# A change to a kernel

A Trainium2 kernel in Tile for eight cores. Each change is traced through the code before it is run; then its result is given, and at the end why.

## The inputs

From the reference program:

~~~python
kernel_name = 'mk_audio_tower_d1_tok_audfeat512_r4_d92cd5'
~~~

The reference program's inputs, by name, type and shape, before any split over the cores:

~~~text
x: bfloat16 [16, 750, 128]
L0_tok_W1: bfloat16 [128, 512]
L0_tok_b1: bfloat16 [512]
L0_tok_W2: bfloat16 [512, 512]
L0_tok_b2: bfloat16 [512]
L0_tok_W3: bfloat16 [512, 1]
L0_tok_b3: bfloat16 [1]
L0_attn_gamma: bfloat16 [128]
L0_attn_beta: bfloat16 [128]
L0_attn_wq1: bfloat16 [512, 128]
L0_attn_wqd: bfloat16 [512, 3]
L0_attn_wk1: bfloat16 [512, 128]
L0_attn_wkd: bfloat16 [512, 3]
L0_attn_wv1: bfloat16 [512, 128]
L0_attn_wvd: bfloat16 [512, 3]
L0_attn_wout: bfloat16 [128, 512]
L0_ffn_gate_w: bfloat16 [128, 16]
L0_ffn_w1: bfloat16 [16, 128, 512]
L0_ffn_b1: bfloat16 [16, 512]
L0_ffn_w2: bfloat16 [16, 512, 128]
L0_ffn_b2: bfloat16 [16, 128]
L0_ffn_sw1: bfloat16 [128, 512]
L0_ffn_sb1: bfloat16 [512]
L0_ffn_sw2: bfloat16 [512, 128]
L0_ffn_sb2: bfloat16 [128]
~~~

## The kernel

This version passes the check below.

~~~python
import math
import numpy as np
import concourse.bass as bass
import concourse.tile as tile
from concourse import mybir
from concourse.kernels.custom_comms.mesh import tile_mesh_alltoall_device
from concourse.replica_groups import PhysicalAddress, get_dma_mask_from_physical, logical_to_physical_core_id
F32 = mybir.dt.float32
F16 = mybir.dt.float16
I32 = mybir.dt.int32
BF16 = mybir.dt.bfloat16
ALU = mybir.AluOpType
ACT = mybir.ActivationFunctionType
AX = mybir.AxisListType
P = 125
GROUPS = [list(range(8))]
EPS = 1e-5
K = 15
NIT = 5
OFF = [0, 125, 375]
POFF = [0, 375, 625]
def input_shard_spec():
    return {"x": (("core_a", "core_b", "hbm"), None, None)}
def _bf16(a):
    import ml_dtypes
    return np.ascontiguousarray(np.asarray(a, np.float32).astype(ml_dtypes.bfloat16))
def kernel(tc, ins, outs):
    nc = tc.nc
    out = outs[0]
    V, S, G, T = nc.vector, nc.scalar, nc.gpsimd, nc.tensor
    def inl(name, arr):
        return nc.inline_tensor(arr, name=name)
    c_ident = inl("c_ident", _bf16(np.eye(128)))
    c_ident16 = inl("c_ident16", np.eye(128).astype(np.float16))
    c_f32 = np.zeros((P, 2 * P + 375 + 1), np.float32)
    c_f32[:, 0:P] = np.triu(np.ones((P, P)), 1)
    c_f32[:, P:2 * P] = 1.0
    c_f32[:, 2 * P:2 * P + 375] = -np.arange(375)
    c_f32[:, 2 * P + 375] = -0.5
    c_f32 = inl("c_f32", c_f32)
    slopes = [2.0 ** -(i + 1) for i in range(8)]
    j = np.arange(375)
    sel = np.zeros((128, 4, 375), np.float32)
    for par in range(2):
        for hh in range(4):
            sl = slopes[2 * hh + par]
            b = 64 * par
            sel[b + hh, hh] = 1.0
            sel[b + 4 + hh, hh] = 1.0
            sel[b + 8, hh] = sl
            sel[b + 9, hh] = sl
            sel[b + 10, hh] = sl * (j // 128 * 128)
            sel[b + 11, hh] = sl * (j % 128)
    c_sel = inl("c_sel", _bf16(sel))
    mc = np.zeros((P, 3, 128), np.float32)
    for ic in range(3):
        i = ic * P + np.arange(P)
        for b in (0, 64):
            mc[:, ic, b + 8] = -(i // 128 * 128)
            mc[:, ic, b + 9] = -(i % 128)
            mc[:, ic, b + 10] = 1
            mc[:, ic, b + 11] = 1
    c_m = inl("c_m", _bf16(mc))
    cm4 = np.zeros((128, 4, P), np.float32)
    g, a = np.arange(64)[:, None], np.arange(P)[None, :]
    for b in (0, 64):
        cm4[b:b + 64, 0] = (a // 2 == g)
        cm4[b:b + 64, 1] = np.where(a < 2 * g, -1e30, 0.0)
        cm4[b:b + 64, 2] = (a == 2 * g + 1)
        cm4[b:b + 64, 3] = np.where(a == 2 * g, -1e30, 0.0)
    c_mask = inl("c_mask", _bf16(cm4))
    steps_k = np.concatenate([np.repeat((np.arange(K) + 1) * 2.0 ** (-5 * i), 48) for i in range(NIT)])
    c_k = inl("c_k", _bf16(np.broadcast_to(np.concatenate([np.ones(P), steps_k]), (P, P + 48 * K * NIT))))
    pm = np.zeros((P, 3, 3, P), np.float32)
    for t in range(375):
        pm[t % P, t // P, t % 3, t // 3] = 1.0
    c_perm = inl("c_perm", pm.astype(np.float16))
    c_iota = inl("c_iota", np.broadcast_to(np.arange(64) + 512.0, (P, 64)).astype(np.float16))
    c_tri = inl("c_tri", _bf16(np.triu(np.ones((P, P)), 1) + 512.0 * np.eye(P)))
    bs = np.zeros((128, 2), np.float32)
    bs[:64, 0] = 1.0
    bs[64:, 1] = 1.0
    c_bs = inl("c_bs", np.tile(bs, (1, 3)))
    with tc.tile_pool(name="cst", bufs=1) as cst, tc.tile_pool(name="work", bufs=2) as wk, \
            tc.tile_pool(name="att", bufs=2) as at, \
            tc.tile_pool(name="ps", bufs=4, space=bass.MemoryType.PSUM) as ps, \
            tc.tile_pool(name="ps2", bufs=2, space=bass.MemoryType.PSUM) as ps2:
        def p1(shape, dt=F32):
            return ps.tile(shape, dt, name="p1", tag="p1")
        def p2(shape, dt=F32):
            return ps2.tile(shape, dt, name="p2", tag="p2")
        def row(ap):
            flat = ap[:] if len(ap.shape) == 1 else ap[:, :].flatten()
            return flat.rearrange("(r c) -> r c", c=128)
        tk_cm = tc.tile_pool(name="tok", bufs=1)
        tk = tk_cm.__enter__()
        rows_a = cst.tile([12, 128], BF16, name="rows_a")
        nc.scalar.dma_start(out=rows_a[0:4, :], in_=row(ins["L0_tok_b1"]))
        x_sb = cst.tile([P, 2, 6, 128], BF16, name="x_sb")
        nc.sync.dma_start(out=x_sb[:, 0], in_=ins["x"][0].rearrange("(p k) c -> p k c", k=6))
        nc.scalar.dma_start(out=rows_a[4:8, :], in_=row(ins["L0_tok_b2"]))
        ident = cst.tile([128, 128], BF16, name="ident")
        nc.sync.dma_start(out=ident[:], in_=c_ident[:, :])
        nc.scalar.dma_start(out=rows_a[8:12, :], in_=row(ins["L0_tok_W3"]))
        w1t = cst.tile([128, 512], BF16, name="w1t")
        nc.sync.dma_start(out=w1t[:], in_=ins["L0_tok_W1"][:, :])
        one1 = wk.tile([1, 8], F32, name="one1", bufs=1)
        V.memset(one1[:], 0.0)
        S.activation(one1[:], one1[:], ACT.Gelu)
        nc.sync.dma_start(out=x_sb[:, 1], in_=ins["x"][1].rearrange("(p k) c -> p k c", k=6))
        w2t = cst.tile([128, 4, 512], BF16, name="w2t")
        nc.sync.dma_start(out=w2t[:], in_=ins["L0_tok_W2"][:, :].rearrange("(k p) d -> p k d", p=128))
        wq_n, wd_n = [], []
        ident16 = cst.tile([128, 128], F16, name="ident16")
        for t in "qkv":
            w = cst.tile([128, 4, 128], BF16, name=f"w{t}n")
            nc.sync.dma_start(out=w[:], in_=ins[f"L0_attn_w{t}1"][:, :].rearrange("(k p) c -> p k c", p=128))
            wq_n.append(w)
            d = tk.tile([128, 512, 3], BF16, name=f"w{t}dn")
            nc.sync.dma_start(out=d[:].rearrange("p d c -> p (d c)"), in_=ins[f"L0_attn_w{t}d"][:, :].flatten()
                              .rearrange("(a f) -> a f", a=1).broadcast_to((128, 1536)))
            wd_n.append(d)
            if t == "q":
                nc.sync.dma_start(out=ident16[:], in_=c_ident16[:, :])
        b3 = cst.tile([P, 1], BF16, name="b3")
        nc.sync.dma_start(out=b3[:], in_=ins["L0_tok_b3"][:].rearrange("(a b) -> a b", a=1).broadcast_to((P, 1)))
        cf = cst.tile([P, 2 * P + 376], F32, name="cf")
        nc.sync.dma_start(out=cf[:], in_=c_f32[:, :])
        stri, ones, negio, mhalf = cf[:, 0:P], cf[:, P:2 * P], cf[:, 2 * P:2 * P + 375], cf[:, 2 * P + 375:2 * P + 376]
        rows_b = cst.tile([70, 128], BF16, name="rows_b")
        r = 0
        where = {}
        for key in ("L0_attn_gamma", "L0_attn_beta", "L0_ffn_sb1", "L0_ffn_b1"):
            n = math.prod(ins[key].shape) // 128
            nc.sync.dma_start(out=rows_b[r:r + n, :], in_=row(ins[key]))
            where[key] = 12 + r
            r += n
        wo_n = cst.tile([128, 512], BF16, name="wo_n")
        nc.sync.dma_start(out=wo_n[:], in_=ins["L0_attn_wout"][:, :])
        selt = cst.tile([128, 4, 375], BF16, name="selt")
        nc.sync.dma_start(out=selt[:], in_=c_sel[:, :, :])
        cmask = cst.tile([128, 4, P], BF16, name="cmask")
        nc.sync.dma_start(out=cmask[:], in_=c_mask[:, :, :])
        Mt = [cst.tile([P, 3, 128], BF16, name=f"Mt{b}") for b in range(2)]
        for b in range(2):
            nc.sync.dma_start(out=Mt[b][:], in_=c_m[:, :, :])
        gw = cst.tile([128, 16], BF16, name="gw")
        nc.sync.dma_start(out=gw[:], in_=ins["L0_ffn_gate_w"][:, :])
        sw1 = cst.tile([128, 512], BF16, name="sw1")
        nc.sync.dma_start(out=sw1[:], in_=ins["L0_ffn_sw1"][:, :])
        sw2 = cst.tile([128, 4, 128], BF16, name="sw2")
        nc.sync.dma_start(out=sw2[:], in_=ins["L0_ffn_sw2"][:, :].rearrange("(k p) c -> p k c", p=128))
        bb2 = cst.tile([17, 128], BF16, name="bb2")
        nc.sync.dma_start(out=bb2[0:16, :], in_=ins["L0_ffn_b2"][:, :])
        nc.sync.dma_start(out=bb2[16:17, :], in_=ins["L0_ffn_sb2"][:].rearrange("(a b) -> a b", a=1))
        kio = cst.tile([P, P + 48 * K], BF16, name="kio")
        nc.sync.dma_start(out=kio[:], in_=c_k[:, 0:P + 48 * K])
        onesb = kio[:, 0:P]
        perm = cst.tile([P, 3, 3, P], F16, name="perm")
        nc.sync.dma_start(out=perm[:], in_=c_perm[:, :, :, :])
        iotaX = cst.tile([P, 64], F16, name="iotaX")
        nc.sync.dma_start(out=iotaX[:], in_=c_iota[:, :])
        tri = cst.tile([P, P], BF16, name="tri")
        nc.sync.dma_start(out=tri[:], in_=c_tri[:, :])
        bsel = cst.tile([128, 3, 2], F32, name="bsel")
        nc.sync.dma_start(out=bsel[:].rearrange("p n b -> p (n b)"), in_=c_bs[:, :])
        idp = cst.tile([P, 3, 4, P + 8], F16, name="idp")
        cols = cst.tile([128, 82], F32, name="cols")
        w3c = cst.tile([128, 4], BF16, name="w3c")
        where["L0_tok_b1"], where["L0_tok_b2"] = 0, 4
        def cols_a():
            pc = p1([128, 12], BF16)
            T.transpose(pc[:], rows_a[:], ident[:12, :12])
            V.tensor_copy(cols[:, 0:12], pc[:])
            V.tensor_copy(w3c[:], pc[:, 8:12])
        def cols_b():
            pc = p1([128, 70], BF16)
            T.transpose(pc[:], rows_b[:], ident[:70, :70])
            V.tensor_copy(cols[:, 12:82], pc[:])
        def col(key, i):
            r0 = where[key]
            return cols[:, r0 + i:r0 + i + 1]
        D = tk.tile([P, 3, 375], F32, name="D")
        for ic in range(3):
            G.iota(D[:, ic, :], pattern=[[1, 375]], base=-ic * P, channel_multiplier=-1, allow_small_or_imprecise_dtypes=True)
            G.affine_select(D[:, ic, :], D[:, ic, :], pattern=[[-1, 375]], compare_op=ALU.is_ge, fill=-3.0e38,
                            base=ic * P, channel_multiplier=1)
        tab = cst.tile([P, 8, 750], F32, name="tab")
        for h in range(8):
            for ic in range(3):
                w = (ic + 1) * P
                G.tensor_scalar(tab[:, h, OFF[ic]:OFF[ic] + w], D[:, ic, 0:w], slopes[h], 1.0, ALU.mult, ALU.mult)
        for n in range(3):
            G.tensor_copy(idp[:, n, :, 0:P], ident16[:P, :P].unsqueeze(1).broadcast_to((P, 4, P)))
        xT = tk.tile([128, 2, 6, P], BF16, name="xT")
        xneg = tk.tile([P, 2, 6, 128], BF16, name="xneg")
        h1 = tk.tile([128, 4, 1500], F16, name="h1")
        h2 = tk.tile([128, 4, 1500], F16, name="h2")
        xTf = xT[:].rearrange("p b k c -> p (b k c)")
        def transp_x(b):
            pt = p2([128, 2, 1024], BF16)
            for k in range(6):
                T.transpose(pt[:, k // 3, (k % 3) * 128:(k % 3) * 128 + P], x_sb[:, b, k, :], ident[:P, :P])
            for h in range(2):
                V.tensor_copy(xT[:, b, 3 * h:3 * h + 3, :], pt[:, h, 0:384].rearrange("p (k c) -> p k c", c=128)[:, :, 0:P])
            V.tensor_scalar(xneg[:, b], x_sb[:, b], -1.0, None, ALU.mult)
        def layer1(b, d):
            pm = p2([128, 2, 512])
            for q in range(2):
                T.matmul(pm[:, q, 0:375], w1t[:, d * 128:(d + 1) * 128], xTf[:, b * 750 + q * 375: b * 750 + q * 375 + 375])
            S.activation(h1[:, d, b * 750:(b + 1) * 750].rearrange("p (q c) -> p q c", q=2), pm[:, :, 0:375], ACT.Gelu,
                         bias=col("L0_tok_b1", d))
        def layer2(b, d):
            pm = p2([128, 2, 512])
            for k in range(4):
                for q in range(2):
                    T.matmul(pm[:, q, 0:375], w2t[:, k, d * 128:(d + 1) * 128],
                             h1[:, k, b * 750 + q * 375: b * 750 + q * 375 + 375], start=(k == 0), stop=(k == 3))
            S.activation(h2[:, d, b * 750:(b + 1) * 750].rearrange("p (q c) -> p q c", q=2), pm[:, :, 0:375], ACT.Gelu,
                         bias=col("L0_tok_b2", d))
        pzs = {}
        def zpart(b, d):
            if d == 0:
                pzs[b] = p1([P, 6])
            for k in range(6):
                T.matmul(pzs[b][:, k:k + 1], h2[:, d, b * 750 + k * P: b * 750 + (k + 1) * P], w3c[:, d:d + 1],
                         start=(d == 0 and k == 0), stop=(d == 3), skip_group_check=True)
        wT = {t: cst.tile([128, 3, 512], F16, name=f"wT{t}") for t in "qkv"}
        woT = cst.tile([128, 4, 128], BF16, name="woT")
        def fold():
            for ti, t in enumerate("qkv"):
                pt = p1([128, 512], BF16)
                for k in range(4):
                    T.transpose(pt[:, k * 128:(k + 1) * 128], wq_n[ti][:, k, :], ident[:])
                yield
                for tap in range(3):
                    V.scalar_tensor_tensor(wT[t][:, tap, :], pt[:], 0.125 if t == "q" else 1.0, wd_n[ti][:, :, tap], ALU.mult, ALU.mult)
                    yield
            pt = p1([128, 512], BF16)
            for k in range(4):
                T.transpose(pt[:, k * 128:(k + 1) * 128], wo_n[:, k * 128:(k + 1) * 128], ident[:])
            V.tensor_copy(woT[:].rearrange("p k c -> p (k c)"), pt[:])
            yield
        b3h = cst.tile([P, 1], F32, name="b3h")
        V.tensor_scalar(b3h[:], b3[:], 0.5, None, ALU.mult)
        h0 = cst.tile([P, 2, 3, 128], F32, name="h0")
        xnT = cst.tile([128, 2, 377], F16, name="xnT")
        V.memset(xnT[:, :, 0:2], 0.0)
        mv = cst.tile([P, 2, 3, 2], F32, name="mv")
        rstd = cst.tile([P, 2, 3], F32, name="rstd")
        vv = cst.tile([P, 2, 3], F32, name="vv")
        def rsqrt_b(b, mul, add):
            V.tensor_scalar(vv[:, b], mv[:, b, :, 1], mul, add, ALU.mult, ALU.add)
            G.tensor_tensor(rstd[:, b], vv[:, b], mhalf.broadcast_to((P, 3)), ALU.pow)
        def resample(b):
            pz = pzs[b]
            imp = wk.tile([P, 6], F32, name="imp")
            S.activation(imp[:], pz[:], ACT.Tanh, bias=b3h[:], scale=0.5)
            if b:
                S.activation(one1[:], one1[:], ACT.Exp)
            V.tensor_scalar(imp[:], imp[:], 0.5, 0.5 + 1e-5, ALU.mult, ALU.add)
            rs = wk.tile([P, 1], F32, name="rs")
            V.reduce_sum(rs[:], imp[:], axis=AX.X)
            pp = p1([P, 2])
            T.matmul(pp[:, 0:1], stri, rs[:])
            T.matmul(pp[:, 1:2], ones, rs[:])
            cs = wk.tile([P, 7], F32, name="cs")
            V.tensor_copy(cs[:, 0:1], pp[:, 0:1])
            V.tensor_tensor_scan(cs[:, 1:7], ones[:, 0:6], imp[:], cs[:, 0:1], ALU.mult, ALU.add)
            sc = wk.tile([P, 1], F32, name="sc")
            V.reciprocal(sc[:], pp[:, 1:2])
            V.tensor_scalar(cs[:], cs[:], sc[:], 375.0, ALU.mult, ALU.mult)
            us, Cs = [], []
            for k in range(7):
                u = tk.tile([P, 375], F16, name="u", bufs=7)
                V.tensor_scalar(u[:], negio, cs[:, k:k + 1], 1.0, ALU.add, ALU.min)
                us.append(u)
                if not b:
                    Cs.append(tk.tile([P, 375], F16, name="C", bufs=7))
                    (S.activation(Cs[k][:], u[:], ACT.Relu) if k % 2 else V.tensor_scalar(Cs[k][:], u[:], 0.0, None, ALU.max))
            yield
            if b:
                for k in range(7):
                    Cs.append(tk.tile([P, 375], F16, name="C", bufs=7))
                    S.activation(Cs[k][:], us[k][:], ACT.Relu)
                    if k in (2, 4):
                        yield
                yield
            px = p1([P, 3, 128])
            first = True
            for k in range(7):
                for n in range(3):
                    cc = Cs[k][:, n * P:(n + 1) * P]
                    if k > 0:
                        T.matmul(px[:, n, :], cc, x_sb[:, b, k - 1, :], start=first, stop=(k == 6), skip_group_check=True)
                        first = False
                    if k < 6:
                        T.matmul(px[:, n, :], cc, xneg[:, b, k, :], start=first, stop=False, skip_group_check=True)
                        first = False
                yield
            (S.copy if b else V.tensor_copy)(h0[:, b], px[:])
            if b:
                yield
            for n in range(3):
                st = wk.tile([P, 6], F32, name="st")
                V.bn_stats(st[:], h0[:, b, n, :])
                V.bn_aggr(mv[:, b, n, :], st[:])
            rsqrt_b(b, 1.0 + EPS, EPS * EPS + EPS)
            yield
            for n in range(3):
                xn = wk.tile([P, 128], F16, name="xn")
                V.tensor_scalar(xn[:], h0[:, b, n, :], mv[:, b, n, 0:1], rstd[:, b, n:n + 1], ALU.subtract, ALU.mult)
                pt = p1([128, P], F16)
                T.transpose(pt[:], xn[:], ident16[:P, :P])
                o = xnT[:, b, 2 + n * P:2 + (n + 1) * P]
                if b:
                    S.activation(o, pt[:], ACT.Identity, bias=col("L0_attn_beta", 0), scale=col("L0_attn_gamma", 0))
                else:
                    V.tensor_scalar(o, pt[:], col("L0_attn_gamma", 0), col("L0_attn_beta", 0), ALU.mult, ALU.add)
                yield
        def steps(g, n=1):
            for _ in range(n):
                next(g, None)
        def drain(*gs):
            gs = list(gs)
            while gs:
                for g in list(gs):
                    try:
                        next(g)
                    except StopIteration:
                        gs.remove(g)
        zw = wk.tile([128, 512], BF16, name="zw", bufs=1)
        V.memset(zw[:], 0.0)
        def warm(n, w=512):
            pw = p2([128, 2, 512])
            for i in range(n):
                T.matmul(pw[:, i % 2, 0:w], zw[:, 0:128], zw[:, 0:w])
        warm(8)
        fo = fold()
        transp_x(0)
        cols_a()
        for d in range(4):
            layer1(0, d)
            if d == 1:
                transp_x(1)
        for d in range(4):
            layer2(0, d)
            steps(fo, 2)
            if d:
                zpart(0, d - 1)
        layer1(1, 0)
        zpart(0, 3)
        rs0 = resample(0)
        steps(rs0)
        cols_b()
        for d in range(1, 4):
            layer1(1, d)
            steps(fo, 2)
        steps(rs0, 2)
        for d in range(4):
            layer2(1, d)
            if d:
                zpart(1, d - 1)
            steps(rs0, 3)
        drain(rs0)
        zpart(1, 3)
        drain(fo)
        warm(8)
        h3 = cst.tile([P, 2, 3, 128], F32, name="h3")
        qks, vts, PTs, Rs = {}, {}, {}, {}
        def qkv(b):
            qk = at.tile([128, 2, 4, 375], F16, name="qk", tag="qk")
            qks[b] = qk
            for d in range(4):
                for ti, t in enumerate("qk"):
                    pm = p1([128, 375])
                    for tap in range(3):
                        T.matmul(pm[:], wT[t][:, tap, d * 128:(d + 1) * 128], xnT[:, b, tap:tap + 375],
                                 start=(tap == 0), stop=(tap == 2))
                    S.copy(qk[:, ti, d, :], pm[:])
                    yield
            vt = at.tile([P, 3, 8, 65], F16, name="vt")
            vts[b] = vt
            V.memset(vt[:, :, :, 64:65], 1.0)
            for jc in range(3):
                pm = p1([P, 512])
                for tap in range(3):
                    T.matmul(pm[:], xnT[:, b, tap + jc * P: tap + (jc + 1) * P], wT["v"][:, tap, :],
                             start=(tap == 0), stop=(tap == 2))
                S.copy(vt[:, jc, :, 0:64], pm[:].rearrange("p (h c) -> p h c", c=64))
                yield
        def smax(b):
            qk = qks[b]
            mx = wk.tile([P, 3, 8], F32, name="mxs")
            for hp in range(4):
                for ic in range(3):
                    w = (ic + 1) * P
                    if b:
                        pss = [p1([P, w])[:] for _ in range(2)]
                    else:
                        pair = p2([P, 2, 512])
                        pss = [pair[:, par, 0:w] for par in range(2)]
                    for par in range(2):
                        sl = slice(64 * par, 64 * par + 64)
                        T.matmul(pss[par], qk[sl, 0, hp, ic * P:(ic + 1) * P], qk[sl, 1, hp, 0:w])
                    for par in range(2):
                        h = 2 * hp + par
                        junk = at.tile([P, 375], F32, name="junk")
                        V.tensor_tensor_reduce(junk[:, 0:w], pss[par], tab[:, h, OFF[ic]:OFF[ic] + w], scale=1.0,
                                               scalar=-3.0e38, op0=ALU.add, op1=ALU.max, accum_out=mx[:, ic, h:h + 1])
                    yield
            R = at.tile([128, 375], BF16, name="R")
            Rs[b] = R
            for par in range(2):
                lo = Mt[b][:, :, 64 * par:64 * par + 4]
                V.tensor_scalar(lo, mx[:, :, par::2], -1.0, None, ALU.mult)
                V.scalar_tensor_tensor(Mt[b][:, :, 64 * par + 4:64 * par + 8], mx[:, :, par::2], -1.0, lo, ALU.mult, ALU.subtract)
            yield
            for ic in range(3):
                pt = p1([128, P], BF16)
                T.transpose(pt[:], Mt[b][:, ic, :], ident[:P, :P])
                V.tensor_copy(R[:, ic * P:(ic + 1) * P], pt[:])
            yield
        def expo(b):
            qk, R = qks[b], Rs[b]
            PT = at.tile([P, 8, 750], F16, name="PT", tag="PT")
            PTs[b] = PT
            sls = [slice(0, 64), slice(64, 128)]
            for hp in range(4):
                for blk in ((0,), (1, 2)):
                    pm = p2([P, 2, 512])
                    for jc in blk:
                        i0 = jc * P
                        w = 375 - i0
                        o = POFF[jc] - POFF[blk[0]]
                        for par in range(2):
                            T.matmul(pm[:, par, o:o + w], qk[sls[par], 1, hp, i0:i0 + P], qk[sls[par], 0, hp, i0:375],
                                     start=(jc < 2), stop=False, skip_group_check=True)
                        for par in range(2):
                            T.matmul(pm[:, par, o:o + w], selt[sls[par], hp, i0:i0 + P], R[sls[par], i0:375], start=False, stop=False,
                                     skip_group_check=True)
                        for m in range(2):
                            for par in range(2):
                                T.matmul(pm[:, par, o:o + P], cmask[sls[par], 2 * m, :], cmask[sls[par], 2 * m + 1, :], start=False,
                                         stop=(m == 1), skip_group_check=True)
                    S.activation(PT[:, 2 * hp:2 * hp + 2, POFF[blk[0]]:POFF[blk[0]] + 375], pm[:, :, 0:375], ACT.Exp)
                    yield
        ons, oTs = {}, {}
        def heads(b, ic, a):
            PT, vt = PTs[b], vts[b]
            if a == 0:
                ons[b, ic] = wk.tile([P, 8, 64], F16, name="on", bufs=4)
            on = ons[b, ic]
            po = p1([P, 4, 65])
            for hh in range(4):
                h = 4 * a + hh
                for jc in range(ic + 1):
                    o = POFF[jc] + (ic - jc) * P
                    T.matmul(po[:, hh, :], PT[:, h, o:o + P], vt[:, jc, h, :], start=(jc == 0), stop=(jc == ic))
            rc = wk.tile([P, 4], F32, name="rc", bufs=3)
            V.reciprocal(rc[:], po[:, :, 64])
            V.tensor_tensor(on[:, 4 * a:4 * a + 4, :], po[:, :, 0:64], rc[:].unsqueeze(2).broadcast_to((P, 4, 64)), ALU.mult)
        def tail(b, ic):
            onf = ons[b, ic][:].rearrange("p h c -> p (h c)")
            pt = p1([128, 4, 128], F16)
            for k in range(4):
                T.transpose(pt[:, k, 0:P], onf[:, k * 128:(k + 1) * 128], ident16[:P, :P])
            oT = wk.tile([128, 4, P], F16, name="oT", bufs=3)
            oTs[b, ic] = oT
            S.copy(oT[:], pt[:, :, 0:P])
        def project(b, ic):
            pr = p1([P, 128])
            for k in range(4):
                T.matmul(pr[:], oTs[b, ic][:, k, :], woT[:, k, :], start=(k == 0), stop=(k == 3))
            yield
            V.tensor_tensor(h3[:, b, ic, :], pr[:], h0[:, b, ic, :], ALU.add)
            yield
            st = wk.tile([P, 6], F32, name="st")
            V.bn_stats(st[:], h3[:, b, ic, :])
            yield
            V.bn_aggr(mv[:, b, ic, :], st[:])
            yield
            V.tensor_scalar(vv[:, b, ic:ic + 1], mv[:, b, ic, 1:2], 1.0, EPS, ALU.mult, ALU.add)
            G.tensor_tensor(rstd[:, b, ic:ic + 1], vv[:, b, ic:ic + 1], mhalf, ALU.pow)
            G.tensor_copy(h316[:, b, ic, :], h3[:, b, ic, :])
            yield
        def proj(b, ic):
            drain(project(b, ic))
        def gate(b, ic):
            c = 3 * b + ic
            V.tensor_scalar(x3[:, c, :], h3[:, b, ic, :], mv[:, b, ic, 0:1], rstd[:, b, ic:ic + 1], ALU.subtract, ALU.mult)
            yield
            pt = p1([128, P], F16)
            T.transpose(pt[:], x3[:, c, :], ident16[:P, :P])
            S.copy(x3T[:, c * P:(c + 1) * P], pt[:])
            yield
            pl = p1([P, 16])
            last["logit"] = T.matmul(pl[:], x3T[:, c * P:(c + 1) * P], gwn[:])
            V.tensor_reduce(nmx[:, c:c + 1], pl[:], AX.X, ALU.min)
            last["exp"] = S.activation(ex[:, c, :], pl[:], ACT.Exp, bias=nmx[:, c:c + 1], scale=-1.0, accum_out=sm[:, c:c + 1])
            yield
        def finish(b):
            bs = slice(3 * b, 3 * b + 3)
            E_ = V if b else G
            V.reciprocal(rsm[:, bs], sm[:, bs])
            E_.tensor_tensor(prob[:, bs], ex[:, bs], rsm[:, bs].unsqueeze(2).broadcast_to((P, 3, 16)), ALU.mult)
            E_.tensor_scalar(key[:P].rearrange("p e c -> p c e")[:, bs], prob[:, bs], 2.0 ** 20, 2.0 ** 20 - 1, ALU.mult, ALU.min)
            for n in range(3):
                G.tensor_copy(idp[:, n, :, P + b::2], prob[:, 3 * b + n].rearrange("p (g j) -> p g j", g=4))
        h316 = cst.tile([P, 2, 3, 128], F16, name="h316")
        x3T = cst.tile([128, 750], F16, name="x3T")
        x3 = cst.tile([P, 6, 128], F16, name="x3")
        gwn = cst.tile([128, 16], BF16, name="gwn")
        V.tensor_scalar(gwn[:], gw[:], -1.0, None, ALU.mult)
        nmx = cst.tile([P, 6], F32, name="nmx")
        ex = cst.tile([P, 6, 16], F32, name="ex")
        sm = cst.tile([P, 6], F32, name="sm")
        rsm = cst.tile([P, 6], F32, name="rsm")
        prob = cst.tile([P, 6, 16], F32, name="prob")
        key = cst.tile([128, 16, 6], I32, name="key")
        V.memset(key[:], 0)
        last = {}
        ordered = tc.manual_schedule(engines={mybir.EngineType.PE, mybir.EngineType.DVE, mybir.EngineType.Activation})
        ordered.__enter__()
        rs1, q0, s0, q1, s1 = resample(1), qkv(0), smax(0), qkv(1), smax(1)
        def run(text):
            gens = {"r": rs1, "q": q0, "s": s0, "Q": q1, "S": s1}
            for ch in text:
                if ch in gens:
                    steps(gens[ch])
        run("r qq r qq r ss r rrr q ss rrrr qr ss r qq ss q rrr ss qq ss")
        tk_cm.__exit__(None, None, None)
        mo_cm = tc.tile_pool(name="moe", bufs=1)
        mo = mo_cm.__enter__()
        ew1 = mo.tile([128, 16, 512], BF16, name="ew1")
        ew2 = mo.tile([128, 16, 4, 128], BF16, name="ew2")
        for e4 in range(4):
            sl = slice(4 * e4, 4 * e4 + 4)
            nc.sync.dma_start(out=ew1[:, sl], in_=ins["L0_ffn_w1"][sl].rearrange("e c h -> c e h"))
            nc.sync.dma_start(out=ew2[:, sl].rearrange("p e k c -> p (e k) c"),
                              in_=ins["L0_ffn_w2"][sl].rearrange("e (k p) c -> p (e k) c", p=128))
        run("QQ s QQ s Q")
        e0, e1 = expo(0), expo(1)
        for ch in "eSeSQSeSQSeSQSeSQSeSQeSQeSSS":
            if ch == "e":
                steps(e0)
            else:
                run(ch)
        drain(e0, q1)
        gs = {(b, ic): gate(b, ic) for b in range(2) for ic in range(3)}
        E = lambda: steps(e1)
        H, R, J, N = heads, tail, proj, lambda b, ic: steps(gs[b, ic], 2)
        H(0, 0, 0)
        drain(s1)
        ordered.__exit__(None, None, None)
        N = lambda b, ic: steps(gs[b, ic])
        E(); H(0, 0, 1); E(); H(0, 1, 0); E(); H(0, 1, 1); R(0, 0); E(); H(0, 2, 0); J(0, 0); R(0, 1); E()
        H(0, 2, 1); J(0, 1); N(0, 0); E(); H(1, 0, 0); R(0, 2); N(0, 0); N(0, 1); E(); H(1, 1, 0); J(0, 2); N(0, 0); N(0, 1)
        N(0, 2)
        tail_order = tc.manual_schedule(engines={mybir.EngineType.PE, mybir.EngineType.DVE, mybir.EngineType.Activation})
        tail_order.__enter__()
        E(); H(1, 2, 0); H(1, 0, 1); N(0, 1); N(0, 2); warm(2, 256); H(1, 1, 1); R(1, 0); H(1, 2, 1); N(0, 2); warm(1); R(1, 1)
        a, b, c = project(1, 0), project(1, 1), project(1, 2)
        steps(a); R(1, 2); steps(a, 4); steps(b); warm(1); steps(c); warm(2)
        for g in (b, b, c, b, c, b, c):
            steps(g)
        N(1, 0); steps(c); N(1, 0); warm(1); N(1, 1); N(1, 1); warm(1); N(1, 0); N(1, 2); N(1, 2); warm(1); N(1, 1); finish(0); N(1, 2)
        warm(4)
        finish(1)
        tail_order.__exit__(None, None, None)
        drain(e1)
        allk = cst.tile([128, 8, 12], I32, name="allk")
        tile_mesh_alltoall_device(tc, allk[:], key[:].rearrange("p (s e) c -> p s (e c)", s=8), replica_groups=GROUPS)
        def hidden_part(hT, w, bias_cols, d):
            pm = p2([128, 2, 512])
            for q in range(2):
                T.matmul(pm[:, q, 0:375], w[:, d * 128:(d + 1) * 128], x3T[:, q * 375:(q + 1) * 375])
            S.activation(hT[:, d, :].rearrange("p (q c) -> p q c", q=2), pm[:, :, 0:375], ACT.Gelu_apprx_tanh, bias=bias_cols(d))
        def hidden(w, bias_cols, dt):
            hT = at.tile([128, 4, 750], dt, name="hT", tag="PT")
            for d in range(4):
                hidden_part(hT, w, bias_cols, d)
            return hT
        def shared():
            hT = at.tile([128, 4, 750], BF16, name="hT", tag="PT")
            for d in range(4):
                hidden_part(hT, sw1[:], lambda d: col("L0_ffn_sb1", d), d)
                if d:
                    yield
            warm(3)
            yield
            yield
            accs.append(p2([P, 2, 512]))
            acc = accs[0]
            for b in range(2):
                for n in range(3):
                    o = acc[:, b, n * 128:(n + 1) * 128]
                    for k in range(4):
                        T.matmul(o, hT[:, k, b * 375 + n:(b + 1) * 375:3], sw2[:, k, :], start=(n == 0 and k == 0), stop=False,
                                 skip_group_check=True)
                    for m in range(3):
                        T.matmul(o, perm[:, m, n, :], h316[:, b, m, :], start=False, stop=False, skip_group_check=True)
                    yield
        kts = [kio[:, P:]]
        for i in range(0, NIT - 1, 2):
            kt = at.tile([P, 2, 48 * K], BF16, name="kt", tag="vt")
            nc.sync.dma_start(out=kt[:], in_=c_k[:, P + 48 * K * (i + 1):P + 48 * K * (i + 3)].rearrange("p (a c) -> p a c", a=2))
            kts += [kt[:, 0], kt[:, 1]]
        accs = []
        sh = shared()
        with tc.issue_after(last["exp"].ins):
            steps(sh, 1)
        mk = cst.tile([128, 8, 12], BF16, name="mk")
        V.memset(mk[:], 0.0)
        unit = cst.tile([P, NIT, K], F32, name="unit")
        for i in range(NIT):
            G.memset(unit[:, i], -2.0 ** (-5 * i))
        dig0 = cst.tile([P, 2, 48], BF16, name="dig0")
        di0 = cst.tile([P, 2, 48], I32, name="di0")
        di = cst.tile([P, NIT - 1, 96], I32, name="di")
        dig = cst.tile([P, NIT - 1, 96], BF16, name="dig")
        search = tc.manual_schedule(engines={mybir.EngineType.PE, mybir.EngineType.DVE})
        search.__enter__()
        V.tensor_scalar(di0[:].rearrange("p e (r c) -> p e r c", c=6), allk[:P].rearrange("p r (e c) -> p e r c", e=2),
                        16, 15, ALU.logical_shift_right, ALU.bitwise_and)
        V.tensor_copy(dig0[:], di0[:])
        v = [dig0[:, e, :] for e in range(2)]
        nk0, nks = {}, {}
        def count(it, e):
            cm = wk.tile([P, K, 48], BF16, name=f"cm{e}")
            V.tensor_tensor(cm[:], v[e].unsqueeze(1).broadcast_to((P, K, 48)), kts[it].rearrange("p (k q) -> p k q", q=48), ALU.is_ge)
            pk = p1([P, K, 6])
            for q in range(8):
                last["count"] = T.matmul(pk[:], onesb, cm[:, :, 6 * q:6 * q + 6], start=(q == 0), stop=(q == 7))
            nk0[e] = pk
        def total(e):
            t = wk.tile([P, K], F32, name=f"nk0{e}")
            V.tensor_reduce(t[:], nk0[e][:], AX.X, ALU.add)
            nk0[e] = t
        def descend(it, e):
            ge = wk.tile([P, K], F32, name=f"ge{e}")
            nks[e] = wk.tile([P, 1], F32, name=f"nk{e}")
            V.scalar_tensor_tensor(ge[:], nk0[e][:], 375.0, unit[:, it], ALU.is_ge, ALU.mult, accum_out=nks[e][:])
        ws = {}
        def widen(it, e):
            ws[e] = wk.tile([P, 48], F32, name=f"w{e}")
            G.tensor_tensor(ws[e][:].rearrange("p (r c) -> p r c", c=6), v[e].rearrange("p (r c) -> p r c", c=6),
                            dig[:, it].rearrange("p (r c) -> p r c", c=12)[:, :, 6 * e:6 * e + 6], ALU.add)
        def refine(it, e):
            vn = wk.tile([P, 48], BF16, name=f"vn{e}")
            S.activation(vn[:], ws[e][:], ACT.Identity, bias=nks[e][:])
            v[e] = vn[:]
        count(0, 0)
        count(0, 1)
        for j in range(1, NIT):
            V.tensor_scalar(di[:, j - 1], allk[:P].rearrange("p r c -> p (r c)"), 16 - 4 * j, 15, ALU.logical_shift_right, ALU.bitwise_and)
            G.tensor_scalar(dig[:, j - 1], di[:, j - 1], 2.0 ** (-5 * j), 1.0, ALU.mult, ALU.mult)
            if j == 1:
                widen(0, 0)
                widen(0, 1)
        steps(sh, 2)
        for it in range(NIT - 1):
            for e in range(2):
                total(e)
                descend(it, e)
                refine(it, e)
                if it < NIT - 2:
                    widen(it + 1, e)
            count(it + 1, 0)
            count(it + 1, 1)
            steps(sh, 2)
        drain(sh)
        acc = accs[0]
        def choose(e):
            V.tensor_scalar(mk[:P, :, 6 * e:6 * e + 6], v[e].rearrange("p (r c) -> p r c", c=6), nks[e][:], 0.0, ALU.add, ALU.is_ge)
        total(0)
        descend(NIT - 1, 0)
        total(1)
        choose(0)
        descend(NIT - 1, 1)
        choose(1)
        search.__exit__(None, None, None)
        mask = cst.tile([128, 8, 12], BF16, name="mask")
        with tc.collective(replica_groups=GROUPS, shared_outs=[mask[:]], sems=1) as cc:
            got = cc.remote_dma_broadcast_einops(mask[:], mk[:], remote_sem=cc.sems[0], rearrange="R P S F -> S P R F")
            last["masks"] = cc.last_trigger
            cc.wait_inc(cc.sems[0], got, acquire=[mask[:]])
        def fill(n, ins):
            with tc.issue_after(ins.ins):
                warm(n)
        fill(3, last["count"])
        mr = mask[:P].rearrange("p r (q n) -> p n (r q)", n=3)
        pp = p1([P, 3, 32])
        T.matmul(pp[:], tri[:], mr, start=True, stop=False, skip_group_check=True)
        T.matmul(pp[:, 1:3, :], onesb, mr[:, 0:1, :].broadcast_to((P, 2, 32)), start=False, stop=False, skip_group_check=True)
        T.matmul(pp[:, 2, :], onesb, mr[:, 1, :], start=False, stop=True, skip_group_check=True)
        posm = cst.tile([P, 3, 32, 2], F16, name="posm")
        pn = p1([P, 32])
        for n in range(3):
            last["pn"] = T.matmul(pn[:], onesb, mr[:, n, :], start=(n == 0), stop=(n == 2))
        fill(2, last["pn"])
        toks, Ss = {}, {}
        def onehot(g, n, q=(0, 8)):
            if n == 0 and q[0] == 0:
                Ss[g] = mo.tile([P, 3, 8, 64], F16, name="Sg", bufs=2)
            w = q[1] - q[0]
            V.tensor_tensor(Ss[g][:, n, q[0]:q[1]].rearrange("p q (s u) -> p q s u", u=2),
                            posm[:, n, 8 * g + q[0]:8 * g + q[1]].unsqueeze(2).broadcast_to((P, w, 32, 2)),
                            iotaX[:].rearrange("p (s u) -> p s u", u=2).unsqueeze(1).broadcast_to((P, w, 32, 2)), ALU.is_equal)
        spare = p2([128, 2, 512])
        def dispatch(g, h):
            pd = spare[:, 1, 0:256] if (g, h) == (0, 1) else p1([128, 512])[:]
            hs = [h] if g == 0 else [0, 1]
            tok = mo.tile([128, 2 * len(hs), 128], F16, name="tok%d" % len(hs), bufs=2)
            for i, h_ in enumerate(hs):
                for e in range(2):
                    toks[4 * g + 2 * h_ + e] = tok[:, 2 * i + e, :]
                es = slice(2 * h_, 2 * h_ + 2)
                Sv = Ss[g][:].rearrange("p n (e b) s -> p n b e s", b=2)
                pv_ = pd[:, 256 * i:256 * i + 256].rearrange("p (e b s) -> p b e s", e=2, b=2)
                for n in range(3):
                    for b in range(2):
                        T.matmul(pv_[:, b], x3[:, 3 * b + n, :], Sv[:, n, b, es], start=(i == 0 and b == 0 and n == 0), stop=(n == 2),
                                 skip_group_check=True)
            S.copy(tok[:].rearrange("p e s -> p (e s)"), pd[:, 0:256 * len(hs)])
        STs, scs, hhs, ys = {}, {}, {}, {}
        def slots_t(e):
            ps_ = p1([128, 3, P + 8])
            Sv = Ss[e // 4][:].rearrange("p n (e b) s -> p n e (b s)", b=2)
            for n in range(3):
                T.matmul(ps_[:, n], Sv[:, n, e % 4], idp[:, n, e // 4], start=(n == 0), stop=(n == 2), skip_group_check=True)
            ST = mo.tile([128, 375], F16, name="ST", bufs=8)
            STs[e] = ST
            V.tensor_copy(ST[:].rearrange("p (n c) -> p n c", n=3), ps_[:, :, 0:P])
            j2 = wk.tile([128, 3, 2], F32, name="j2")
            sc = wk.tile([128, 1], F32, name="scr", bufs=8)
            scs[e] = sc
            V.tensor_tensor_reduce(j2[:], ps_[:, :, P + 2 * (e % 4):P + 2 * (e % 4) + 2], bsel[:], scale=1.0, scalar=0.0, op0=ALU.mult, op1=ALU.add, accum_out=sc[:])
        def ffn1(e):
            ph = p1([128, 4, 128])
            hh = mo.tile([128, 4, 128], BF16, name="hh", bufs=4)
            hhs[e] = hh
            for d in range(4):
                T.matmul(ph[:, d, :], ew1[:, e, d * 128:(d + 1) * 128], toks[e])
            for d in range(4):
                S.activation(hh[:, d, :], ph[:, d, :], ACT.Gelu_apprx_tanh, bias=col("L0_ffn_b1", 4 * e + d))
        def ffn2(e):
            py = spare[:, e % 2, 0:128] if e < 14 else p1([128, 128])[:]
            for k in range(4):
                T.matmul(py, hhs[e][:, k, :], ew2[:, e, k, :], start=(k == 0), stop=(k == 3), skip_group_check=True)
            y = mo.tile([128, 128], BF16, name="y", bufs=6)
            ys[e] = y
            V.tensor_scalar(y[:], py, scs[e][:], None, ALU.mult)
        def combine(e):
            for n in range(3):
                for b in range(2):
                    sl = slice(64 * b, 64 * b + 64)
                    T.matmul(acc[:, b, n * 128:(n + 1) * 128], STs[e][sl, n::3], ys[e][sl, :], start=False, stop=(e == 15),
                             skip_group_check=True)
        gt16 = cst.tile([P, 6, 17], F16, name="gt16")
        V.memset(gt16[:], 1.0)
        routed = tc.manual_schedule(engines={mybir.EngineType.PE, mybir.EngineType.DVE})
        routed.__enter__()
        for n in range(3):
            (S.copy if n else V.tensor_copy)(posm[:, n], pp[:, n].unsqueeze(2).broadcast_to((P, 32, 2)))
            onehot(0, n, (0, 4))
        dispatch(0, 0)
        for n in range(3):
            onehot(0, n, (4, 8))
        slots_t(0)
        ffn1(0)
        dispatch(0, 1)
        cnt = cst.tile([P, 1], F32, name="cnt")
        V.tensor_reduce(cnt[:], pn[:], AX.X, ALU.max)
        cnti = cst.tile([P, 1], I32, name="cnti")
        V.tensor_copy(cnti[:], cnt[:])
        V.tensor_tensor(gt16[:, :, 0:16], mask[:P].rearrange("p r (e c) -> p c (r e)", e=2), prob[:], ALU.mult)
        for n in range(3):
            onehot(1, n)
        gT = cst.tile([17, 750], F16, name="gT")
        for e in range(16):
            if e:
                slots_t(e)
                ffn1(e)
            if e >= 2:
                ffn2(e - 2)
            for f in {4: (0, 1), 7: (2, 3, 4), 11: (5, 6, 7, 8), 15: (9, 10, 11, 12)}.get(e, ()):
                combine(f)
            if e % 4 == 2 and e // 4 < 3:
                dispatch(e // 4 + 1, 0)
            if 3 <= e < 10 and e % 4 != 2:
                onehot((e + 1) // 4 + 1, (e + 1) % 4)
            if e == 2:
                pg = p1([17, 6, 128], F16)
                for c in range(6):
                    T.transpose(pg[:, c, 0:P], gt16[:, c, :], ident16[:P, :P])
                V.tensor_copy(gT[:].rearrange("p (n c) -> p n c", n=6), pg[:, :, 0:P])
            if e == 4:
                for b in range(2):
                    for n in range(3):
                        T.matmul(acc[:, b, n * 128:(n + 1) * 128], gT[:, b * 375 + n:(b + 1) * 375:3], bb2[:], start=False, stop=False,
                                 skip_group_check=True)
        ffn2(14)
        combine(13)
        ffn2(15)
        combine(14)
        combine(15)
        routed.__exit__(None, None, None)
        most = nc.values_load(cnti[0:1, 0:1], min_val=0, max_val=375)
        fin = [cst.tile([128, 384], BF16, name=f"fin{b}") for b in range(2)]
        every = [at.tile([128, 8, 384], BF16, name=f"every{b}", tag="qk") for b in range(2)]
        outv = out[:, :, :].rearrange("(r b) (p n) d -> b p r (n d)", b=2, n=3)
        for b in range(2):
            V.memset(fin[b][:], 0.0)
            with tc.issue_after(last["masks"].ins):
                G.memset(every[b][:], 0.0)
        for b in range(2):
            (V.tensor_copy if b else S.copy)(fin[b][:P], acc[:, b, 0:384])
        with tc.If(most > 64):
            gr = cst.tile([P, 3, 32], F16, name="gr")
            for n in range(3):
                V.scalar_tensor_tensor(gr[:, n].rearrange("p (g c) -> p g c", g=4), posm[:, n, :, 0].rearrange("p (g c) -> p g c", g=4), 575.0,
                                       idp[:, n, :, P:P + 8], ALU.is_gt, ALU.mult)
            pg = p1([P, 3, 32])
            for n in range(3):
                for m in range(3):
                    T.matmul(pg[:, n, :], perm[:, m, n, :], gr[:, m, :], start=(m == 0), stop=(m == 2))
            grs = cst.tile([P, 3, 32], F32, name="grs")
            V.tensor_copy(grs[:], pg[:])
            accx = cst.tile([P, 2, 384], F32, name="accx")
            for b in range(2):
                V.tensor_copy(accx[:, b], acc[:, b, 0:384])
            for e in range(16):
                hT = hidden(ew1[:, e, :], lambda d: col("L0_ffn_b1", 4 * e + d), BF16)
                for b in range(2):
                    for n in range(3):
                        py = p1([P, 128])
                        for k in range(4):
                            T.matmul(py[:], hT[:, k, b * 375 + n:(b + 1) * 375:3], ew2[:, e, k, :], start=(k == 0), stop=(k == 3))
                        o = accx[:, b, n * 128:(n + 1) * 128]
                        V.scalar_tensor_tensor(o, py[:], grs[:, n, 2 * e + b:2 * e + b + 1], o, ALU.mult, ALU.add)
            for b in range(2):
                V.tensor_copy(fin[b][:P], accx[:, b])
        with tc.collective(replica_groups=GROUPS, shared_outs=[every[0][:], every[1][:]], sems=2) as cc:
            for arm in tc.SwitchCoreId([mybir.EngineType.Pool], n=256):
                rank, first = arm.logical % 8, arm.logical - arm.logical % 8
                phys = [logical_to_physical_core_id(first + r, arm.node_id_4) for r in range(8)]
                masks = [get_dma_mask_from_physical(phys[r], phys[0]) for r in range(8)]
                to = PhysicalAddress.from_phys(phys[0], node_id=arm.node_id_4)
                if rank:
                    for b in range(2):
                        cc.remote_dma(every[b][:, rank, :], fin[b][:], remote_sem=cc.sems[b], pid=to.pnc, routing_id=to.rid,
                                      dma_engine_mask=masks[rank])
                else:
                    cc.wait_entry_barrier(synchronizes=[every[0][:], every[1][:]])
                    for b in range(2):
                        cc.wait_inc(cc.sems[b], sum(bin(m).count("1") for m in masks[1:]), acquire=[every[b][:]])
        for b in range(2):
            nc.sync.dma_start(out=outv[b][:, 0], in_=fin[b][:P])
        for b in range(2):
            nc.sync.dma_start(out=outv[b][:, 1:4], in_=every[b][:P, 1:4])
            nc.scalar.dma_start(out=outv[b][:, 4:8], in_=every[b][:P, 4:8])
        mo_cm.__exit__(None, None, None)
~~~

## The check

Each version is built for the chip and then run in the instruction-level simulator with its race detector on. The run must end, and the outputs must be finite and agree with the reference within bounds. A version can fail by a data race, a semaphore race, a deadlock, NaN or inf, wrong values, a read of memory that it has not written, or a refusal by the build. The simulator fills memory that was never written with NaN and refuses most reads of bytes that still belong to an earlier tile. Tile gives a tile its slot at its first write; tiles of one tag take their slots in the order in which the code first writes them, while other ready work may be reordered; a deadlock over slots is found when the kernel is built.

## Change 1, to the kernel above

~~~diff
--- before.py
+++ after.py
@@ -61,14 +61,6 @@
             mc[:, ic, b + 10] = 1
             mc[:, ic, b + 11] = 1
     c_m = inl("c_m", _bf16(mc))
-    cm4 = np.zeros((128, 4, P), np.float32)
-    g, a = np.arange(64)[:, None], np.arange(P)[None, :]
-    for b in (0, 64):
-        cm4[b:b + 64, 0] = (a // 2 == g)
-        cm4[b:b + 64, 1] = np.where(a < 2 * g, -1e30, 0.0)
-        cm4[b:b + 64, 2] = (a == 2 * g + 1)
-        cm4[b:b + 64, 3] = np.where(a == 2 * g, -1e30, 0.0)
-    c_mask = inl("c_mask", _bf16(cm4))
     steps_k = np.concatenate([np.repeat((np.arange(K) + 1) * 2.0 ** (-5 * i), 48) for i in range(NIT)])
     c_k = inl("c_k", _bf16(np.broadcast_to(np.concatenate([np.ones(P), steps_k]), (P, P + 48 * K * NIT))))
     pm = np.zeros((P, 3, 3, P), np.float32)
@@ -139,8 +131,6 @@
         nc.sync.dma_start(out=wo_n[:], in_=ins["L0_attn_wout"][:, :])
         selt = cst.tile([128, 4, 375], BF16, name="selt")
         nc.sync.dma_start(out=selt[:], in_=c_sel[:, :, :])
-        cmask = cst.tile([128, 4, P], BF16, name="cmask")
-        nc.sync.dma_start(out=cmask[:], in_=c_mask[:, :, :])
         Mt = [cst.tile([P, 3, 128], BF16, name=f"Mt{b}") for b in range(2)]
         for b in range(2):
             nc.sync.dma_start(out=Mt[b][:], in_=c_m[:, :, :])
@@ -437,13 +427,12 @@
                             T.matmul(pm[:, par, o:o + w], qk[sls[par], 1, hp, i0:i0 + P], qk[sls[par], 0, hp, i0:375],
                                      start=(jc < 2), stop=False, skip_group_check=True)
                         for par in range(2):
-                            T.matmul(pm[:, par, o:o + w], selt[sls[par], hp, i0:i0 + P], R[sls[par], i0:375], start=False, stop=False,
+                            T.matmul(pm[:, par, o:o + w], selt[sls[par], hp, i0:i0 + P], R[sls[par], i0:375], start=False, stop=True,
                                      skip_group_check=True)
-                        for m in range(2):
-                            for par in range(2):
-                                T.matmul(pm[:, par, o:o + P], cmask[sls[par], 2 * m, :], cmask[sls[par], 2 * m + 1, :], start=False,
-                                         stop=(m == 1), skip_group_check=True)
                     S.activation(PT[:, 2 * hp:2 * hp + 2, POFF[blk[0]]:POFF[blk[0]] + 375], pm[:, :, 0:375], ACT.Exp)
+                    for jc in blk:
+                        diag = PT[:, 2 * hp:2 * hp + 2, POFF[jc]:POFF[jc] + P]
+                        G.affine_select(diag, diag, pattern=[[0, 2], [1, P]], compare_op=ALU.is_ge, fill=0.0, base=0, channel_multiplier=-1)
                     yield
         ons, oTs = {}, {}
         def heads(b, ic, a):
~~~

### Trace

1. The diff, hunk by hunk.
 - Hunk 1 drops the host array `cm4` and the inline tensor `c_mask`.
 - Hunk 2 drops the SBUF tile `cmask` [128, 4, 125] BF16 in pool `cst`, and its load on the sync queue.
 - Hunk 3, in `expo`, drops the four mask matmuls per `jc` into `pm` (tag `p2`, two banks, one per `par`) and moves `stop=True` to the `selt` matmul.
 - Hunk 3 also adds, after the Exp, one GpSimd `affine_select` per `jc`, in place on `PT[:, 2*hp:2*hp+2, POFF[jc]:POFF[jc]+P]` (F16, tag `PT`).

2. Removed names. `cmask` is read only by the deleted matmuls. `g` and `a` from the deleted host lines are bound afresh where they appear later: `def steps(g, n=1)`, `for g in (b, b, c, ...)`, `a, b, c = project(...)`, and `a` as a parameter of `heads`. The `b` of the deleted loop is likewise rebound by every later loop. Nothing dangles. Space in `cst` shrinks by 4*125*2 = 1000 bytes per partition, padded to 1024.

3. PSUM accumulation without the mask matmuls. Block `(0,)`: `i0 = 0`, `w = 375`, `o = 0`; the qk matmul has `start=True`, and the `selt` matmul adds over the same 375 columns. Block `(1, 2)`, `jc = 1`: `i0 = 125`, `w = 250`, `o = 0`, `start=True`, which clears the written bits of the bank. `jc = 2`: `i0 = 250`, `w = 125`, `o = 625-375 = 250`, `start=False`; columns 250..374 have clear bits, so the qk matmul overwrites them and `selt` adds. The Trainium skill's PSUM page states both that the first flag clears the whole bank and that a clear bit means overwrite. The Exp reads `pm[:, :, 0:375]`, every column of which was written. `par` 0 and 1 lie in separate banks, and the stop flag has no effect on the data. The sums are sound.

4. Geometry of the new select. The partition is the key within the block, since `qk[.., 1, hp, i0:i0+P]` is the stationary operand. The free index is the query, from `i0` on. For `jc = 0` the slice is columns 0..124, for `jc = 1` 375..499, for `jc = 2` 625..749; each starts at query `i0`, so each is the diagonal block. The expression with `pattern=[[0, 2], [1, P]]`, base 0 and multiplier -1 is `i - p`. `is_ge` keeps query >= key and fills 0.0 elsewhere. For p = 0 all 125 stay; for p = 124 only the last stays. Columns after the diagonal block have query > key throughout. The old masks also cut exactly the entries a < p: masks 0 and 1 give -1e30 where a < 2*(p//2), and masks 2 and 3 add a = p-1 for odd p. The selected triangle matches.

5. Legality and order. `affine_select` works on SBUF, so the rule that GpSimd cannot reach PSUM is not touched. The same instruction is used in place on `D` with a two-sided pattern argument. The operand is [125, 2, 125] and the pattern counts are 2 and 125, which agree. Is there a race with the Exp that writes or the matmul in `heads` that reads? All three access the tile `PT`, so the tile dependencies place waits ACT to Pool and Pool to PE. Consecutive Pool instructions touch different columns, and each core stays on its own partitions, so the skew between Q7 cores that the skill describes does not matter.

6. Slots and deadlock. `manual_schedule` fixes PE, DVE and Activation; Pool is not in that set. A Pool select depends only on its Exp, which depends on matmuls written earlier. `heads(0, 0, 0)` comes after `drain(e0, q1)`, so every select of batch 0 is already written. For batch 1, `E()` is called once before the first of the listed H steps and eight times in all: the E calls before `H(1, 0, 0)` number 7 and cover hp 0, 1, 2 and half of hp 3. `heads(1, 0, 0)` needs heads 0..3 only, all from hp 0 and 1. `H(1, 1, 0)` follows the next E, and `H(1, 2, 0)` follows more. No read precedes its writer in the code, and no cycle appears.

7. Values before the select. What does Exp now see at masked positions? The score is q·k plus the `sel` terms. Rows b+8 and b+9 give -slope*i, rows b+10 and b+11 give +slope*j, and rows b..b+7 give minus the row maximum. So the exponent is q_i·k_j + slope*(j - i) - m_i. In the passing version -1e30 is added where j > i, so Exp gives 0 there.

8. The bound on m_i. `smax` takes its maximum with `tab`, which holds -3e38*slope for j > i because `D` was filled there with -3.0e38. So m_i covers only causal keys, and it does not bound the exponent for j > i. There slope*(j - i) is positive.

9. Numbers. Head 0 has slope 0.5. In block `jc = 0`, query i = 0 and key j = 124 give a bias of +62. For i = 0 the only causal key is 0, so m_0 = q_0·k_0 and the exponent is 62 + q_0·(k_124 - k_0). Head 1 gives 31, head 2 gives 15.5. `PT` is F16, whose largest finite value is 65504, ln = 11.09. Exp(62) is about 8e26: finite in fp32, infinite once stored in F16. To stay below 11.09, the q·k difference would have to be under -51 at that corner, and similarly over thousands of head-0 entries with j - i above 23. The 0.125 scale in `wT` for q and the normalised inputs make that implausible. So the Exp writes inf into `PT` in the diagonal blocks, in both batches.

10. Does the inf survive? `affine_select` replaces rather than multiplies, so the filled entries become 0.0 and no inf*0 arises. The matmul in `heads` then reads finite values, and causal entries have exponents near or below 0. The final outputs would be as before. The inf still stands in an intermediate tile, produced by the ScalarE and read by the Pool instruction. The kernel elsewhere keeps its sentinels finite (-3.0e38, and -1e30 in the passing version). Whether the simulator objects to an infinite intermediate is not shown by the code; the failure list names inf "on the way".

11. Weighing. Accumulation, geometry, ordering and slots close. The single hazard is the fp16 overflow of unmasked Exp, present on every schedule. If only the final outputs are examined for finiteness, the select cleans it and the version passes. With an inf in an intermediate counted, the first Exp of `expo(0)`, at hp = 0 and block `(0,)`, meets it. The forecast is an inf on the way.

Verdict before the run: it produces NaN or inf (chance of passing: 30 in 100).

### Result

The version produced NaN or inf.

~~~text
concourse.bass_interp.WorkerFailure: Worker process crashed during simulation: 1 (exit code 1), 2 (exit code 1), 3 (exit code 1), 4 (exit code 1), 5 (exit code 1), 6 (exit code 1), 7 (exit code 1), 8 (exit code 1)
Worker 1 raised bass_rust.NonfiniteError: PT_902 has 8301 nonfinite elements, 26.5632%
(The other workers' errors are in this exception's `raised`, and on stderr.)
~~~

## Trying a fix

Step 9 found it: the 8301 nonfinite elements of `PT_902` are unmasked exponents past F16's 11.09; 26.5632% implies 31250 elements, one [125, 2, 125] `diag` view, likely at hp = 0. The repair here bounds the scores before the F16 store; a DVE minimum of 8 leaves causal scores unchanged.

~~~diff
--- before.py
+++ after.py
@@ -430,4 +430,5 @@
                             T.matmul(pm[:, par, o:o + w], selt[sls[par], hp, i0:i0 + P], R[sls[par], i0:375], start=False, stop=True,
                                      skip_group_check=True)
+                    V.tensor_scalar(pm[:, :, 0:375], pm[:, :, 0:375], 8.0, None, ALU.min)
                     S.activation(PT[:, 2 * hp:2 * hp + 2, POFF[blk[0]]:POFF[blk[0]] + 375], pm[:, :, 0:375], ACT.Exp)
                     for jc in blk:
~~~

Exp now stores at most about 2981, finite in F16, and the select turns the masked entries into 0.0. Causal exponents stay near or below 0, so the clamp never changes them. No tile is added. The 16 new DVE instructions wait only for matmuls written earlier, so no slot cycle is expected. What remains is some risk in the F32 in-place PSUM access, in the changed schedule or in a fault that the infinities hid. Chance of passing: 85 in 100.

The patched version passed the check.

The pass confirms that bounding the scores removes the nonfinite operand and that the clamped F32 access in PSUM builds and runs; the patched version was not run on a chip. The patch removes the fault that the check reports and keeps the change whole, but each Exp now waits for a DVE instruction over all 375 columns, off-diagonal ones included. Clamping only each `jc`'s diagonal columns of `pm` would be narrower; it is untested. That `hp` was 0 is still only likely.

## Why change 1 failed

The rule comes from the message: a nonfinite float operand read by `affine_select` ends the run, even where the instruction would overwrite it. Before the change, the mask matmuls put -1e30 into `pm`, so Exp gave 0 at future keys, although the row maximum in `R` never covered them. An `affine_select` applied after this Exp, reading `PT` as F16, therefore needs the future entries to be finite in F16.

On a chip (not run) only the checker objects: the select replaces the future entries with 0.0 before `heads` reads them, and the causal entries are unaffected.

The trace in hindsight. Steps 8 and 9 decided it, and both hold.

Step 6 is false in "the E calls before `H(1, 0, 0)` number 7 and cover hp 0, 1, 2 and half of hp 3": there are 6, covering hp 0 to 2. Its ordering conclusion stands, because that call needs only hp 0 and 1. Step 5 is wrong to call the pattern argument on `D` two-sided: it is the single pair `[[-1, 375]]`. The select's legality does not turn on that, and the patched version, which keeps the selects, passed.

Step 10 left open whether an infinite intermediate is refused; the message settles that this one is. Its claim that the failure list names inf "on the way" is false: the check as printed lists only "NaN or inf". Step 11 has the first Exp meet the check; the size of the reported operand places the report likely at the select's read of an Exp's output.

To carry over. When a mask moves from before an Exp to after it, check whether the subtracted maximum covers the now unmasked entries and whether the result fits the output dtype, since this simulator refuses an `affine_select` that reads nonfinite float entries, even if it overwrites them.
